# A change to a kernel

A Trainium2 kernel in raw Bass. Each change is traced through the code before it is run; then its result is given, and at the end why.

## The inputs

From the reference program:

~~~python
kernel_name = 'mk_recurrent_d4_jaxref_r8_ff26d2'
~~~

The reference program's inputs, by name, type and shape:

~~~text
L0_attn_x: float32 [2, 1024, 128]
L0_attn_Wq: float32 [128, 1024]
L0_attn_bq: float32 [1024]
L0_attn_Wk: float32 [128, 256]
L0_attn_bk: float32 [256]
L0_attn_Wv: float32 [128, 256]
L0_attn_bv: float32 [256]
L0_attn_Wo: float32 [1024, 128]
L0_attn_bo: float32 [128]
L0_ffn_Wr: float32 [128, 8]
L0_ffn_W1: float32 [8, 128, 512]
L0_ffn_b1: float32 [8, 512]
L0_ffn_W2: float32 [8, 512, 128]
L0_ffn_b2: float32 [8, 128]
L1_attn_W_K: float32 [16, 64, 128]
L1_attn_W_Q: float32 [16, 64, 128]
L1_attn_W_V: float32 [16, 64, 128]
L1_attn_W_O: float32 [128, 1024]
L1_ffn_Wr: float32 [128, 8]
L1_ffn_Wg: float32 [8, 128, 64]
L1_ffn_Wu: float32 [8, 128, 64]
L1_ffn_Wd: float32 [8, 64, 128]
L1_ffn_Sg: float32 [128, 128]
L1_ffn_Su: float32 [128, 128]
L1_ffn_Sd: float32 [128, 128]
L1_ffn_expert_bias: float32 [8]
L2_attn_w_qkv: float32 [128, 1536]
L2_attn_b_qkv: float32 [1536]
L2_attn_w_fc: float32 [512, 128]
L2_attn_b_fc: float32 [128]
L2_attn_gamma: float32 [128]
L2_attn_beta: float32 [128]
L2_ffn_w1_w: float32 [512, 128]
L2_ffn_w1_s: float32 [512]
L2_ffn_w2_w: float32 [512, 128]
L2_ffn_w2_s: float32 [512]
L2_ffn_h1_w: float32 [512, 512]
L2_ffn_h1_s: float32 [512]
L2_ffn_h2_w: float32 [512, 512]
L2_ffn_h2_s: float32 [512]
L2_ffn_w3_w: float32 [128, 512]
L2_ffn_w3_s: float32 [128]
L3_attn_Wq: float32 [128, 1024]
L3_attn_Wkv: float32 [128, 64]
L3_attn_null_kv: float32 [64]
L3_attn_Wout: float32 [1024, 128]
L3_ffn_Wr: float32 [128, 8]
L3_ffn_br: float32 [8]
L3_ffn_W1: float32 [8, 128, 512]
L3_ffn_b1: float32 [8, 512]
L3_ffn_W2: float32 [8, 512, 128]
L3_ffn_b2: float32 [8, 128]
~~~

## The kernel

This version passes the check below. Parts that the changes do not touch are left out, as marked.

~~~python
import numpy as np
import concourse.bass as bass
from concourse import mybir
from contextlib import ExitStack
F = mybir.dt.float32
FR = mybir.dt.float32r
BF = mybir.dt.bfloat16
U32 = mybir.dt.uint32
I32 = mybir.dt.int32
ALU = mybir.AluOpType
AF = mybir.ActivationFunctionType
X = mybir.AxisListType.X
# ... lines 13 to 21 left out
PIECES = {0: (("Wq", 0, 512, "wq"), ("Wq", 512, 512, "wq"), ("Wq_rot", 0, 512, "rq"), ("Wq_rot", 512, 512, "rq"),
# ... lines 23 to 31 left out
    def wait_ge(self, sem, count):
        if count > self.passed.get(sem.name, 0):
            self.eng.wait_ge(sem, count)
            self.passed[sem.name] = count
# ... lines 36 to 38 left out
    def mark(self, ins):
        ins.then_inc(self.sem, 1)
        self.n += 1
    def settle(self):
        self.stream.wait_ge(self.sem, self.n)
BANKS = {"xT": ("misc", 1), "rt_p": ("aux", 1), "rt_t": ("aux", 1), "rt_off": ("aux", 1), "rt_t2": ("aux", 1),
         "rt_rows": ("aux", 1), "bis": ("aux", 1), "bis_room": ("aux", 1), "bis_off": ("aux", 1),
         "q": ("aux", 1), "k": ("aux", 1), "max": ("aux", 1), "rows": ("aux", 1), "sn": ("aux", 1), "v": ("aux", 1),
         "score": ("score", 2), "pv0": ("pv", 1), "close": ("aux", 1), "out": ("aux", 1),
         "cols": ("tr", 1), "up": ("up", 1), "down": ("dn", 1),
# ... lines 49 to 55 stand in the diff
FAMILY = {k: "rt_v" for k in ("rt_w", "rt_sm", "rt_sm2", "rt_top", "rt_pn", "rt_scan", "rt_slot", "slots", "rt1_a", "rt1_b",
                              "rt3_a", "bis0", "bis_n", "bis_d", "bis_end", "bis_in", "bis_slot")}
FAMILY.update({"f2g": "f2t", "f2h": "f2t", "ln1": "ln", "aln1": "ln"})
class Order:
    def __init__(self):
        self.items, self.place, self.kinds, self.step = [], {}, {}, {}
        self.bank, self.turn, self.taken, self.fills, self.held = {}, {}, [0] * 8, [0] * 8, {}
    def add(self, *item):
        kind = item[0]
        self.kinds[kind] = self.kinds.get(kind, 0) + 1
        assert item not in self.place, item
        self.place[item] = self.kinds[kind]
        self.items.append(item)
        self.held = {b: until for b, until in self.held.items() if until != item}
        fam = FAMILY.get(kind)
        if kind == "f2h" and item[1]:
            fam = None
        if fam:
            self.kinds[fam] = self.step[item] = self.kinds.get(fam, 0) + 1
        name = kind if kind not in FIRST else kind + "0" if item[FIRST[kind]] == 0 else None
        if name in BANKS:
            pool, n = BANKS[name]
            if kind in ("q", "k") and item[1] == 0:
                n = 2
            got = []
            for _ in range(n):
                turn = self.turn.setdefault(pool, list(POOLS[pool]))
                b = next(x for x in turn if x not in self.held)
# ... lines 84 to 90 stand in the diff
            self.bank[item] = got
    def extend(self, items):
        for it in items:
            self.add(*it)
    def nth(self, *item):
        return self.place[item]
# ... lines 97 to 100 left out
def kv_of(L, h):
    return {0: h // 4, 1: h, 3: 0}[L]
# ... lines 103 to 137 stand in the diff
    od.add("kqz", L)
    if L == 3:
# ... lines 140 to 189 stand in the diff
    out = [[("rt_w", L)]] + [[("rt_p", L, g)] for g in range(4)]
# ... lines 191 to 199 left out
        return out
# ... lines 201 to 211 stand in the diff
    od.extend([("ew", L, 0), ("eld", L), ("xrows", L, 1), ("ew", L, 1), ("esplit", L, 0), ("xrows", L, 2), ("cols", L, 0), ("ew", L, 2)])
# ... lines 213 to 282 left out
        for it in att[:2]:
            od.extend(it)
        att = att[2:]
        for it in ffn[:1]:
# ... lines 287 to 300 left out
    od = Order()
# ... lines 302 to 326 left out
    od = whole_order()
# ... lines 328 to 330 left out
def memory(nc, ctx):
    uid = [0]
    def sb(stack, name, shape, dt=F):
        uid[0] += 1
        return stack.enter_context(nc.sbuf_tensor(f"{name}_{uid[0]}", shape, dt))
# ... lines 336 to 339 left out
    m.xh, m.xl = sb(ctx, "xh", [128, T]), sb(ctx, "xl", [128, T])
    m.ident = sb(ctx, "ident", [128, 128])
    m.maskQ = sb(ctx, "maskQ", [128, 512])
    m.ones = sb(ctx, "ones", [128, 64])
# ... lines 344 to 350 left out
    m.R, m.A, m.E = {}, {}, {}
# ... lines 352 to 365 left out
        r.S, r.kept, r.fidx, r.trash = (sb(stack, n, [128, NT, 2]) for n in ("S", "kept", "fidx", "trash"))
# ... lines 367 to 372 left out
        return r
# ... lines 374 to 380 stand in the diff
        if L == 0:
            a.rq = sb(stack, "rqh", [128, 1024]), sb(stack, "rql", [128, 1024])
            a.rk = sb(stack, "rkh", [128, 256]), sb(stack, "rkl", [128, 256])
# ... lines 384 to 390 stand in the diff
        a.wo = sb(stack, "wo", [128, 8, 128])
        a.qA, a.qB = ([sb(stack, f"q{n}{i}", [128, 512]) for i in range(6)] for n in "AB")
        a.kA, a.kB = ([sb(stack, f"k{n}{i}", [128, 1024]) for i in range(KV[L])] for n in "AB")
        a.vt = sb(stack, "vt", [128, 8, nv])
# ... lines 395 to 406 stand in the diff
    def experts(stack, L):
# ... lines 408 to 425 left out
        f.sel, f.selr = sb(stack, "sel", [8, 4, 128]), sb(stack, "selr", [8, 4, 128])
# ... lines 427 to 450 left out
    for L in (0, 1, 3):
# ... lines 452 to 465 left out
    m.bank = [ctx.enter_context(nc.psum_tensor(f"P{i}", [128, 512], F)) for i in range(8)]
    return m
def signals(nc, ctx):
    s = Box()
    def one(name):
        return ctx.enter_context(nc.semaphore(name))
    def some(name, n):
        return [one(f"{name}{i}") for i in range(n)]
    s.phase = one("phase")
    s.full, s.free = some("full", 8), some("free", 8)
# ... lines 476 to 495 stand in the diff
    s.f_in, s.u_in, s.t_in, s.a2_in, s.a2w_in, s.h_in = one("f_in"), some("u_in", 2), some("t_in", 2), one("a2_in"), some("a2w_in", 3), one("h_in")
    return s
class Plan:
    def __init__(self, od, s):
        self.od, self.s = od, s
        self.chunks = [(L, b, p, c) for L in ATT for b in range(2) for p in range(8) for c in range(2)]
        self.first = {L: min(i for i, ch in enumerate(self.chunks) if ch[0] == L) for L in ATT}
        self.rt = [it for it in od.items if it[0] in ("q", "k") and it[1] == 0]
        self.tiles = {L: [it for it in od.items if it[0] == "score" and it[1] == L] for L in ATT}
        self.parts = {it: i for L in ATT for i, it in enumerate(self.tiles[L])}
        self.heads, used = {}, [0] * 4
        self.k_act, self.k_vec, n, v = {}, {}, 0, 0
        for it in od.items:
            if it[0] == "k" and it[4] == 0:
                L, b, kp = it[1:4]
                for h in [2 * kp, 2 * kp + 1] if L != 3 else [0]:
                    slot = b if L == 3 else h % 4
                    self.heads[L, b, h] = slot, used[slot]
# ... lines 514 to 533 stand in the diff
    def filled(self, *item):
        b, _, f = self.od.bank[item][-1]
        return self.s.full[b], f
# ... lines 537 to 545 stand in the diff
    def q_slot(self, L, b, p, c):
# ... lines 547 to 553 stand in the diff
        return [2 * kp, 2 * kp + 1] if L != 3 else [0]
    def k_before(self, L, b, h):
        slot, use = self.heads[L, b, h]
        for (l, bb, hh), (sl, u) in self.heads.items():
# ... lines 558 to 560 left out
def tensor_program(nc, m, s, pl):
    od, P = pl.od, nc.tensor
    w = Stream(P)
    def mm(out, lhs, rhs, start, stop):
        return P.matmul(out, lhs, rhs, start=start, stop=stop)
    def mm3(out, lh, ll, rh, rl, start, stop):
        mm(out, lh.bitcast(FR), rh.bitcast(FR), start, False)
        mm(out, ll.bitcast(FR), rh.bitcast(FR), False, False)
        return mm(out, lh.bitcast(FR), rl.bitcast(FR), False, stop)
    def run(eng):
        phase = 0
        for item in od.items:
# ... lines 573 to 606 left out
            elif kind == "v":
# ... lines 608 to 614 left out
                mm3(ps[:, 0:wv], m.xh[:, rows], m.xl[:, rows], a.wv[0][:, o:o + wv], a.wv[1][:, o:o + wv], True, True).then_inc(s.full[b], 1)
            elif kind == "sn":
                a = m.A[3]
                w.wait_ge(s.null_v, 1)
# ... lines 619 to 640 stand in the diff
            elif kind == "rows":
# ... lines 642 to 649 stand in the diff
                wide = width(c, kt)
                ww = max(wide, 256)
                w.wait_ge(s.kqz, od.nth("kqz", L))
                if L == 0:
                    w.wait_ge(s.q_lo, od.nth("qlo", L, bb, p, c))
                else:
                    w.wait_ge(*pl.emptied("q", L, bb, p, c))
                for r in range(2):
# ... lines 658 to 672 stand in the diff
                    w.wait_ge(s.free[b], uses)
                    mm(st[:, 512 - ww:512], l1.bitcast(FR), a.qA[2 * slot + r][:, 512 - ww:512].bitcast(FR), True, False)
                    mm(st[:, 512 - ww:512], l2.bitcast(FR), a.qB[2 * slot + r][:, 512 - ww:512].bitcast(FR), False, True).then_inc(s.full[b], 1)
            elif kind == "pv":
# ... lines 677 to 682 left out
                for r in range(2):
                    hv = kv_of(L, 2 * p + r) * 64
                    if ("sel",) + k in od.place:
                        w.wait_ge(s.sel, od.nth("sel", *k))
# ... lines 687 to 713 stand in the diff
                t.then_inc(s.full[b], 1)
# ... lines 715 to 915 left out
def scalar_program(nc, m, s, pl):
    od, S = pl.od, nc.scalar
    w = Stream(S)
    own = Own(w, s.act)
    def run(eng):
        phase = 0
        for item in od.items:
# ... lines 923 to 946 left out
            elif kind == "xT":
# ... lines 948 to 950 left out
                if L == 2:
                    w.wait_ge(*pl.filled("f1u", g, 4))
                if L == 3:
                    w.wait_ge(*pl.filled("f2g", g, 3))
                    w.wait_ge(*pl.filled("a2v", g // 2, 3, 1))
# ... lines 956 to 967 stand in the diff
            elif kind == "qhi":
# ... lines 969 to 980 left out
            elif kind == "khi":
# ... lines 982 to 989 left out
                for r, h in enumerate(pl.key_heads(L, kp)):
                    old = pl.k_before(L, bb, h)
                    if old:
# ... lines 993 to 1001 stand in the diff
                w.wait_ge(s.full[b], f)
                if bb:
                    w.wait_ge(s.pv, od.nth("pv", L, 0, 7, 1, kts(L, 1)[-1]))
                S.copy(m.A[L].vt[:, n, o:o + wide], ps[:, 0:wide]).then_inc(s.free[b], 1)
            elif kind == "rows":
# ... lines 1007 to 1009 left out
                if i >= 2:
# ... lines 1011 to 1017 stand in the diff
                wide = width(c, kt)
                w.wait_ge(s.w_lo, od.nth("wsp", L, len(PIECES[L]) - 1))
                for r in range(2):
                    b, _, f = od.bank[item][r]
# ... lines 1022 to 1041 stand in the diff
                S.copy(m.wrh[:].bitcast(FR), m.R[L].wr[:]).then_inc(s.rt_wh, 1)
# ... lines 1043 to 1209 left out
def gpsimd_program(nc, m, s, pl, d, xgd, yd):
    od, G = pl.od, nc.gpsimd
    w = Stream(G)
    own = Own(w, s.pool)
    def run(eng):
        phase = 0
        for item in od.items:
# ... lines 1217 to 1230 left out
            elif kind == "sel":
# ... lines 1232 to 1234 left out
                eb, ek, _ = od.bank["score", L, bb, p, c, kt][1]
# ... lines 1236 to 1242 stand in the diff
                wide = width(c, kt)
                sl, old = slice(512 - wide, 512), pl.earlier(L, bb, p, c, 2)
                for r in range(2):
# ... lines 1246 to 1251 left out
                    if kt == 1:
# ... lines 1253 to 1256 left out
                        if wide < 512:
# ... lines 1258 to 1264 stand in the diff
                r = m.R[L]
# ... lines 1266 to 1289 left out
                                ALU.add).then_inc(s.resid, 1)
# ... lines 1291 to 1297 stand in the diff
    ov = out.rearrange("b (n p) d -> p (b n) d", p=128)
# ... lines 1299 to 1302 left out
    def run(eng):
        phase = 0
        for item in od.items:
# ... lines 1306 to 1354 left out
            elif kind == "qhi":
# ... lines 1356 to 1358 left out
                w.wait_ge(s.q_hi, 2 * n)
                Y.dma_start(a.qA[2 * slot + 1][0:64, :], a.qA[2 * slot + 1][64:128, :]).then_inc(s.q_dma[2 * slot + 1], 16)
            elif kind == "khi":
# ... lines 1362 to 1370 stand in the diff
                a, (slot, _) = m.A[L], pl.q_slot(*k)
                row = a.mrow[pl.chunk(*k) % 2]
                w.wait_ge(s.kqz, od.nth("kqz", L))
                w.wait_ge(*pl.emptied("rows", *k))
# ... lines 1375 to 1380 stand in the diff
                Y.dma_start(m.stage[i][:, 0:src.shape[1]], src).then_inc(s.early[i], 16)
# ... lines 1382 to 1453 left out
def vector_program(nc, m, s, pl):
    od, V = pl.od, nc.vector
    w = Stream(V)
    own = Own(w, s.vec)
    def chain(ins):
        own.mark(ins)
        own.settle()
# ... lines 1461 to 1467 left out
    def run(eng):
        phase = 0
        for item in od.items:
# ... lines 1471 to 1571 left out
            elif kind == "klo":
# ... lines 1573 to 1580 left out
                for r, h in enumerate(hs):
# ... lines 1582 to 1589 stand in the diff
                        V.tensor_tensor(a.kA[slot][64:128, cs].bitcast(FR), src[64 * r:64 * r + 64, :], a.kA[slot][0:64, cs],
                                        ALU.subtract).then_inc(done, 1)
            elif kind == "v" and k[0] == 0:
                L, bb, n, o = k
# ... lines 1594 to 1599 left out
            elif kind == "max":
                L, bb, p, c, r, i, part = k
                n = pl.chunk(L, bb, p, c)
                wide = 128 * (i + 1) if part == c else 512
# ... lines 1604 to 1644 stand in the diff
                ld, y = a.rd
                b, _, _ = od.bank[("close",) + k][0]
                w.wait_ge(s.inv, od.nth("close", *k))
# ... lines 1648 to 1692 left out
            elif kind == "rt_top":
# ... lines 1694 to 1708 left out
                else:
                    w.wait_ge(s.rt_v, od.step["rt_top", L, 2])
                    chain(V.tensor_copy(r.ixf[:], r.ix8[:, :, 0:2]))
                    for kk in range(2):
                        ins = V.tensor_tensor(r.oh[:, :, kk, :], m.iota[:].unsqueeze(1).broadcast_to([128, NT, 8]),
# ... lines 1714 to 1873 left out
            elif kind == "comb":
# ... lines 1875 to 1877 left out
                for t in range(4):
                    n = 4 * g + t
                    w.wait_ge(s.c_act, 4 * od.nth(*item) - 3 + t)
                    ins = V.scalar_tensor_tensor(out=m.xf[:, n, :], in0=buf[:, t, :], scalar=m.wk[:, n, 1:2], in1=m.xf[:, n, :],
# ... lines 1882 to 1994 left out
def build_in(nc, d, out, od, ctx):
    m, s = memory(nc, ctx), signals(nc, ctx)
# ... lines 1997 to 2008 stand in the diff
    col = lambda v: c(v.reshape(-1, 128).T)
    rows = lambda v: c(np.broadcast_to(v.reshape(1, -1), (128, v.size)))
# ... lines 2011 to 2016 left out
    for L in (0, 3):
# ... lines 2018 to 2057 left out
    sel = np.zeros((8, 4, 128), np.float32)
# ... lines 2059 to 2061 left out
    inv = (np.float32(1.0) / np.float32(10000.0) ** (np.arange(0, 64, 2, dtype=np.float32) / np.float32(64))).astype(np.float32)
# ... lines 2063 to 2081 left out
~~~

## The check

Each version is built for the chip and then run in the instruction-level simulator with its race detector on. The run must end, and the outputs must be finite and agree with the reference within bounds. A version can fail by a data race, a semaphore race, a deadlock, NaN or inf, wrong values, a read of memory that it has not written, or a refusal by the build. The simulator fills memory that was never written with NaN and refuses most reads of bytes that still belong to an earlier tile.

## Change 1, to the kernel above

~~~diff
--- before.py
+++ after.py
@@ -49,7 +49,7 @@
          "f1g": ("f1", 1), "f1u": ("f1", 1), "f1w": ("f1", 1), "f1d": ("f1d", 1),
          "a2qk": ("big", 1), "a2v": ("big", 1), "a2s0": ("a2s", 1), "a2o": ("big", 1), "a2f0": ("a2f", 1),
          "f2g": ("f2", 2), "f2h": ("f2", 1), "f2d0": ("f2d", 1)}
-HELD = {"close": "div", "q": "qlo", "k": "klo"}
+HELD = {"close": "div",  "q": "qlo", "k": "klo"}
 FIRST = {"pv": 5, "a2s": 2, "a2f": 3, "f2d": 2}
 POOLS = {"aux": (4, 5, 6, 2), "score": (0, 1), "pv": (3, 7), "misc": (3, 7), "up": (0, 1, 2, 3), "dn": (4, 5), "tr": (6, 7),
          "f1": (0, 1, 2, 4, 5), "f1d": (6,), "big": (0, 1, 2), "a2s": (3,), "a2f": (7,), "f2": (4, 5), "f2d": (6,)}
@@ -84,7 +84,7 @@
                 turn.remove(b)
                 turn.append(b)
                 if kind in HELD and (kind == "close" or item[1] != 0):
-                    self.held[b] = (HELD[kind],) + item[1:]
+                    self.held[b] = ("dsum" if kind == "close" and item[1] == 3 else HELD[kind],) + item[1:]
                 self.fills[b] += kind != "pv"
                 got.append((b, self.taken[b], self.fills[b]))
                 self.taken[b] += 1
@@ -103,35 +103,21 @@
 def k_groups(L):
     return {0: ((0, 0), (1, 4)), 1: tuple((p, p) for p in range(8)), 3: ((0, 0),)}[L]
 def width(c, kt):
-    return 512 if kt == 8 else min(512, 512 * (c + 1) - 128 * kt)
+    return min(512, 512 * (c + 1) - 128 * kt)
 def kts(L, c):
-    return list(range(4 * c + 4)) + ([8] if L == 3 else [])
-def prepare(L, b, p):
-    lag = 0.025 if L == 0 else 0.0
-    kp = [g for g, at in k_groups(L) if at == p]
-    out = []
-    for c, at in enumerate((0.0, 0.32)):
-        out += [(at, ("q", L, b, p, c)), (at + 0.03 + lag, ("qhi", L, b, p, c)), (at + 0.045 + lag, ("qlo", L, b, p, c))]
-        if L == 0:
-            out.append((at + 0.02, ("radd", L, "q", b, p, c)))
-        if kp:
-            at += 0.03 if L != 0 else 0.08
-            out += [(at, ("k", L, b, kp[0], c)), (at + 0.03 + lag, ("khi", L, b, kp[0], c)), (at + 0.045 + lag, ("klo", L, b, kp[0], c))]
-            if L == 0:
-                out.append((at + 0.02, ("radd", L, "k", b, kp[0], c)))
-        at += 0.14 + lag
-        if c == 0:
-            units = [("max", L, b, p, 0, r, i, 0) for i in range(4) for r in range(2)]
-            end = at + 0.25
-            out.append((end + 0.06, ("rows", L, b, p, 0)))
-        else:
-            units = [("max", L, b, p, 1, r, i, part) for part in range(2) for i in range(4) for r in range(2)]
-            end = 1.0
-        out += [(at + (end - at) * (n // 2 * 2) / len(units), it) for n, it in enumerate(units)]
-    if L == 3:
-        out.append((1.02, ("mxc", L, b, p, 1)))
-    out.append((1.08, ("rows", L, b, p, 1)))
-    return sorted(out, key=lambda e: e[0])
+    return list(range(4 * c + 4))
+ROUNDS = ((0, 0), (0, 2), (1, 0), (1, 2), (1, 4), (1, 6))
+def project(L, kind, b, p, c):
+    out = [(kind, L, b, p, c)]
+    if L == 0:
+        out.append(("radd", L, kind, b, p, c))
+    return out + [(kind + "hi", L, b, p, c), (kind + "lo", L, b, p, c)]
+def row_items(L, b, p, c):
+    return ([("mxc", L, b, p, c), ("mxe", L, b, p, c)] if L == 3 else []) + [("rows", L, b, p, c)]
+def maxima(L, b, p):
+    first = [[("max", L, b, p, 0, r, i, 0) for i in h for r in range(2)] for h in ((0, 1), (2, 3))]
+    second = [[("max", L, b, p, 1, r, i, part) for i in h for r in range(2)] for part in range(2) for h in ((0, 1), (2, 3))]
+    return first + second
 def value_items(L, b):
     return [("v", L, b, n, o) for o in range(0, NV[L], 512) for n in range(8)]
 def attention_order(od, L, behind):
@@ -140,50 +126,90 @@
         od.add("null", L)
         od.add("sn", L)
     jobs = [(b, p) for b in range(2) for p in range(8)]
-    for _, it in prepare(L, 0, 0):
-        od.add(*it)
-    od.extend(value_items(L, 0))
     behind = list(behind)
-    pending, todo, waiting, slot = [], [], [], 0
-    def weigh(it):
-        od.add("pv", *it)
-        if it[4] == kts(L, it[3])[-1]:
-            pending.extend([(slot + 1, ("close",) + it[:4]), (slot + 2, ("div",) + it[:4]), (slot + 4, ("out",) + it[:4])])
+    def keys(j):
+        return [g for g, at in k_groups(L) if at == jobs[j][1]] if j < 16 else []
+    def side():
+        if behind:
+            od.extend(behind.pop(0))
+    b, p = jobs[0]
+    vals = value_items(L, b)
+    quarter = len(vals) // 4
+    for c in range(2):
+        od.extend(project(L, "q", b, p, c) + project(L, "k", b, keys(0)[0], c) + vals[:quarter])
+        del vals[:quarter]
+    groups = maxima(L, b, p)
+    od.extend(groups[0] + vals[:quarter] + groups[1] + vals[quarter:] + groups[2] + row_items(L, b, p, 0) + groups[3] + groups[4])
+    if L == 3:
+        od.add("nrd", L, b, p, 0)
+    od.extend(groups[5])
+    late = []
     for j, (b, p) in enumerate(jobs):
-        if j < 15:
-            todo = sorted(todo + [(j + at, it) for at, it in prepare(L, *jobs[j + 1])], key=lambda e: e[0])
-        steps = [(c, kt) for c in range(2) for kt in kts(L, c)]
-        cost = [0.8 + 2.0 * width(c, kt) / 512 for c, kt in steps]
-        if j and p == 0:
-            while waiting:
-                weigh(waiting.pop(0)[1])
-            od.extend(value_items(L, b))
-        for s, (c, kt) in enumerate(steps):
-            while c == 1 and kt == 0 and any(it[0] == "rows" and it[1:] == (L, b, p, 1) for _, it in todo):
-                od.add(*todo.pop(0)[1])
-            od.add("score", L, b, p, c, kt)
-            waiting.append((slot, (L, b, p, c, kt)))
-            for part in range(2):
-                now = j + (sum(cost[:s]) + cost[s] * (part + 1) / 2) / sum(cost)
-                while todo and todo[0][0] < now:
-                    od.add(*todo.pop(0)[1])
-                if j and behind:
-                    od.extend(behind.pop(0))
-                if not part:
-                    while waiting and slot - waiting[0][0] >= 2:
-                        weigh(waiting.pop(0)[1])
-                    if 4 * c <= kt < 8:
-                        od.add("sel", L, b, p, c, kt)
-                    for due in [x for x in pending if x[0] <= slot]:
-                        pending.remove(due)
-                        od.add(*due[1])
-            slot += 1
-        while todo and j < 15 and any(it[1] == L and it[0] in ("q", "max") or it[0] == "rows" and it[4] == 0 for _, it in todo):
-            od.add(*todo.pop(0)[1])
-    while waiting:
-        weigh(waiting.pop(0)[1])
-    for _, it in sorted(pending, key=lambda e: e[0]):
-        od.add(*it)
+        for r, (c, kt) in enumerate(ROUNDS):
+            nxt = jobs[j + 1] if j < 15 else None
+            after = []
+            def score(kt):
+                od.add("score", L, b, p, c, kt)
+                if kt >= 4 * c:
+                    od.add("sel", L, b, p, c, kt)
+                if kt:
+                    od.add("add", L, b, p, c, kt)
+            score(kt)
+            if j:
+                side()
+            if r == 0 and nxt:
+                od.extend(project(L, "q", *nxt, 0))
+                if keys(j + 1):
+                    pr = project(L, "k", nxt[0], keys(j + 1)[0], 0)
+                    od.extend(pr[:-2])
+                    after = pr[-2:]
+            if r == 1:
+                rows = row_items(L, b, p, 1)
+                od.extend(rows[:-1])
+                after = rows[-1:]
+                if j == 8:
+                    od.extend(value_items(L, 1))
+            if r == 2 and L == 3:
+                od.add("nrd", L, b, p, 1)
+            if r == 2 and nxt:
+                od.extend(project(L, "q", *nxt, 1))
+            if r == 3 and j:
+                od.add("out", L, *jobs[j - 1], 1)
+            if r == 4 and nxt:
+                if keys(j + 1):
+                    pr = project(L, "k", nxt[0], keys(j + 1)[0], 1)
+                    od.extend(pr[:-2])
+                    after = pr[-2:]
+                rows = row_items(L, *nxt, 0)
+                od.extend(rows[:-1])
+                after = after + rows[-1:]
+            if r == 5 and L == 3 and nxt:
+                od.add("nrd", L, *nxt, 0)
+            if r == 5:
+                od.add("out", L, b, p, 0)
+            if j:
+                side()
+            score(kt + 1)
+            od.extend(after)
+            if j:
+                side()
+            closed = (jobs[j - 1] + (1,)) if r == 1 and j else (b, p, 0) if r == 3 else None
+            if closed:
+                od.add("close", L, *closed)
+                if L == 3:
+                    od.add("dsum", L, *closed)
+            od.extend(late)
+            late = [("pv", L, b, p, c, kt), ("pv", L, b, p, c, kt + 1)]
+            if r == 0 and j:
+                od.extend(maxima(L, b, p)[5])
+            elif r and nxt:
+                od.extend(maxima(L, *nxt)[r - 1])
+            if closed:
+                od.add("div", L, *closed)
+            if j:
+                side()
+    od.extend(late)
+    od.extend([(k, L, 1, 7, 1) for k in ("close", "dsum", "div", "out") if L == 3 or k != "dsum"])
     for items in behind:
         od.extend(items)
 def router_order(L):
@@ -201,11 +227,11 @@
     if L == 3:
         out += [[("rt3_a", L)], [], [("rt_t", L, 0)], [], [("bis0", L)]]
         for bit in range(29, -1, -1):
-            out += [[("bis_n", L, bit)], [], [("bis", L, bit)], [], [("bis_d", L, bit)]]
+            out += [[("bis_n", L, bit)], [], [], [("bis", L, bit)], [], [("bis_d", L, bit)]]
         out += [[("bis_end", L)], [], [("bis_room", L)], [], [("bis_in", L)], [], [("bis_off", L)], [], [("bis_slot", L)], [],
                 [("rt_t2", L, 0)], [], [("slots", L)], []]
     for i in range(32):
-        out += [[("disp", L, i)], [], [], []]
+        out += [[("disp", L, i)], [], []]
     return out
 def expert_order(od, L):
     n, per = UNITS[L], UNITS[L] // 8
@@ -374,7 +400,7 @@
     def attention(stack, L):
         a = Box()
         nk, nv = NK[L], NV[L]
-        a.pr = [sb(stack, f"pr{i}", [128, 2, 512]) for i in range(5 if L == 3 else 4)]
+        a.pr = [sb(stack, f"pr{i}", [128, 2, 512]) for i in range(4)]
         a.wq = sb(stack, "wqh", [128, 1024]), sb(stack, "wql", [128, 1024])
         a.wk = sb(stack, "wkh", [128, nk]), sb(stack, "wkl", [128, nk])
         a.wv = a.wk if L == 3 else (sb(stack, "wvh", [128, nv]), sb(stack, "wvl", [128, nv]))
@@ -384,7 +410,6 @@
             a.cosT, a.sinT = sb(stack, "cosT", [128, 1024]), sb(stack, "sinT", [128, 1024])
             a.bcol, a.bv, a.bo = sb(stack, "bcol", [128, 20]), sb(stack, "bv", [128, 256]), sb(stack, "bo", [128, 128])
             a.rt = [[sb(stack, f"rt{i}{j}", [128, 512]) for j in range(2)] for i in range(3)]
-            a.khb = sb(stack, "khb", [128, 512])
         a.split = {"wq": a.wq, "wk": a.wk, "wv": a.wv}
         if L == 0:
             a.split.update(rq=a.rq, rk=a.rk)
@@ -395,12 +420,12 @@
         a.acc = [sb(stack, f"acc{i}", [128, 512]) for i in range(4)]
         a.z = [sb(stack, f"z{i}", [128, 512]) for i in range(2)]
         a.rd = [sb(stack, f"rd{i}", [128, 512]) for i in range(2)]
-        a.mx = [sb(stack, f"mx{i}", [128, 2, 2, 4]) for i in range(2)]
-        a.mrow = [sb(stack, f"mr{i}", [8, 128]) for i in range(2)]
+        a.mx = [sb(stack, f"mx{i}", [128, 40 if L == 3 else 16]) for i in range(2)]
+        a.mrow = [sb(stack, f"mr{i}", [40 if L == 3 else 8, 128]) for i in range(2)]
         if L == 3:
             a.nulr, a.ncol = sb(stack, "nulr", [128, 64]), sb(stack, "ncol", [128, 128])
-            a.nA, a.nB = sb(stack, "nA", [128, 128]), sb(stack, "nB", [128, 128])
-            a.vnul, a.one0 = sb(stack, "vnul", [128, 64]), sb(stack, "one0", [128, 64])
+            a.nr = [sb(stack, f"nr{i}", [128, 512]) for i in range(2)]
+            a.Ul, a.Ut = sb(stack, "Ul", [128, 16]), sb(stack, "Ut", [128, 16])
             a.U, a.Us, a.sn = sb(stack, "U", [128, 16]), sb(stack, "Us", [128, 16]), sb(stack, "sn", [128, NT, 16])
             a.tmpu = sb(stack, "tmpu", [128, 16, 64])
         return a
@@ -476,20 +501,21 @@
     s.pv = one("pv")
     s.vec = one("vec_step")
     s.const, s.w_lo, s.eps, s.shift, s.xn_v = one("const"), one("w_lo"), one("eps"), one("shift"), one("xn_v")
-    s.k_lo, s.q_lo, s.mxc = one("k_lo"), one("q_lo"), one("mxc")
+    s.k_lo, s.q_lo, s.mxc, s.z3 = one("k_lo"), one("q_lo"), one("mxc"), one("z3")
+    s.mxe, s.n_out, s.n_in = one("mxe"), one("n_out"), some("n_in", 2)
     s.null_v, s.rt_v, s.rt_id, s.xup, s.comb = one("null_v"), one("rt_v"), one("rt_id"), one("xup"), one("comb")
     s.e_lo, s.e_to, s.f1_lo, s.f2_hs, s.f2_lo = one("e_lo"), one("e_to"), one("f1_lo"), one("f2_hs"), one("f2_lo")
     s.a2_lo, s.a2_sub, s.a2_att = one("a2_lo"), one("a2_sub"), one("a2_att")
     s.act = one("act_step")
     s.w_hi, s.root, s.xn_a, s.x_hi = one("w_hi"), one("root"), one("xn_a"), one("x_hi")
-    s.q_hi, s.k_hi, s.inv, s.null_a = one("q_hi"), one("k_hi"), one("inv"), one("null_a")
+    s.q_hi, s.k_hi, s.inv = one("q_hi"), one("k_hi"), one("inv")
     s.rt_wh, s.rt_exp, s.xs, s.c_act, s.silu = one("rt_wh"), one("rt_exp"), one("xs"), one("c_act"), one("silu")
     s.e_hi, s.e_x, s.f1_hi, s.f2_hi, s.f2_act, s.a2_hi, s.a2_exp = (
         one("e_hi"), one("e_x"), one("f1_hi"), one("f2_hi"), one("f2_act"), one("a2_hi"), one("a2_exp"))
     s.pool, s.kqz, s.radd, s.sel, s.acc, s.ab0, s.resid = one("pool_step"), one("kqz"), one("radd"), one("sel"), one("acc"), one("ab0"), one("resid")
     s.x_in, s.const_in, s.rt_in, s.a_in, s.w_raw = some("x_in", 4), one("const_in"), one("rt_in"), one("a_in"), some("w_raw", 7)
     s.zx, s.zy = {0: one("zx0"), 3: one("zx3")}, {0: one("zy0"), 3: one("zy3")}
-    s.q_dma, s.k_dma = some("q_dma", 6), [some(f"k_dma{i}_", 2) for i in range(4)]
+    s.q_dma, s.k_dma = some("q_dma", 6), {i: some(f"k_dma{i}_", 2) for i in (0, 2)}
     s.disp, s.x_rows0, s.x_rows = some("disp", 2), one("x_rows0"), some("x_rows_", 4)
     s.early, s.e_in, s.w1_in, s.w2_in, s.y_out = some("early", 2), one("e_in"), some("w1_in", 3), some("w2_in", 5), some("y_out", 4)
     s.rows_in, s.out = some("rows_in", 4), some("out", 4)
@@ -514,20 +540,15 @@
                     used[slot] += 1
             if it[0] == "khi":
                 self.k_act[it[1:]] = n
-                n += {0: 3, 1: 2, 3: 1}[it[1]]
+                n += {0: 4, 1: 3, 3: 2}[it[1]]
             if it[0] == "klo":
                 self.k_vec[it[1:]] = v
                 v += {0: 2, 1: 1, 3: 0}[it[1]]
-        self.merged, n = {}, 0
-        for it in od.items:
-            if it[0] == "mxc":
-                n += 1
-                self.merged[it[1:]] = n
         self.adds, n = {}, 0
         for it in od.items:
-            if it[0] == "pv" and 0 < it[5] < 8:
+            if it[0] == "add":
                 n += 2
-                self.adds[it] = n
+                self.adds[it[1:]] = n
     def emptied(self, *item):
         b, k, _ = self.od.bank[item][-1]
         return self.s.free[b], k + 1
@@ -537,9 +558,18 @@
     def chunk(self, L, b, p, c):
         return chunk_no(L, b, p, c)
     def largest(self, L, b, p, c):
-        if (L, b, p, c) in self.merged:
-            return self.s.mxc, self.merged[L, b, p, c]
+        if L == 3:
+            return self.s.mxe, self.od.nth("mxe", L, b, p, c)
         return self.emptied("max", L, b, p, c, 1, 3, c)
+    def weighed(self, L, b, p, c):
+        if L == 3:
+            return self.s.z3, self.od.nth("div", L, b, p, c) - self.od.nth("div", 3, 0, 0, 0) + 1
+        return self.emptied("pv", L, b, p, c, 0)
+    def key_copies(self, L, b, p, r, part):
+        h = kv_of(L, 2 * p + r)
+        kp = h // 2 if L != 3 else 0
+        at = h - self.key_heads(L, kp)[0]
+        return self.k_act[L, b, kp, part] + {0: 2 * at + 1 + r, 1: 1 + 2 * r, 3: 1 + r}[L]
     def earlier(self, L, b, p, c, n):
         i = chunk_no(L, b, p, c) - n
         return self.chunks[i] if i >= self.first[L] else None
@@ -547,7 +577,7 @@
         i = chunk_no(L, b, p, c)
         return i % 3, i // 3
     def tile_slot(self, L, b, p, c, kt):
-        n = 5 if L == 3 else 4
+        n = 4
         i = self.parts["score", L, b, p, c, kt]
         return i % n, self.tiles[L][i - n][1:] if i >= n else None
     def key_heads(self, L, kp):
@@ -619,22 +649,18 @@
                 w.wait_ge(*pl.emptied("xT", 3, 3))
                 w.wait_ge(s.free[b], uses)
                 for n in range(NT):
-                    t = mm(ps[:, n * 16:n * 16 + 16], m.xh[:, n * 128:n * 128 + 128].bitcast(FR), a.U[:].bitcast(FR), True, True)
+                    sl = slice(n * 128, n * 128 + 128)
+                    t = mm3(ps[:, n * 16:n * 16 + 16], m.xh[:, sl], m.xl[:, sl], a.U[:], a.Ul[:], True, True)
                 t.then_inc(s.full[b], 1)
             elif kind == "max":
                 L, bb, p, c, r, i, part = k
                 a, (slot, _) = m.A[L], pl.q_slot(L, bb, p, c)
                 h = kv_of(L, 2 * p + r)
-                ks, kuse = pl.heads[L, bb, h]
-                rows, keys = slice(64 * r, 64 * r + 64), (a.kA, a.kB)[r][ks]
+                rows, keys = slice(64 * r, 64 * r + 64), (a.kA, a.kB)[r][pl.heads[L, bb, h][0]]
                 wide = 128 * (i + 1) if part == c else 512
                 ww = max(wide, 256)
                 w.wait_ge(s.q_hi, 2 * od.nth("qhi", L, bb, p, c) - 1 + r)
-                if r == 0:
-                    kp = h // 2 if L != 3 else 0
-                    w.wait_ge(s.k_hi, pl.k_act[L, bb, kp, part] + 1 + (h - pl.key_heads(L, kp)[0]))
-                else:
-                    w.wait_ge(s.k_dma[ks][part], 16 * kuse + 16)
+                w.wait_ge(s.k_hi, pl.key_copies(L, bb, p, r, part))
                 w.wait_ge(s.free[b], uses)
                 mm(ps[:, 0:ww], a.qA[2 * slot + r][rows, i * 128:i * 128 + 128].bitcast(FR),
                    keys[rows, part * 512:part * 512 + ww].bitcast(FR), True, True).then_inc(s.full[b], 1)
@@ -642,8 +668,8 @@
                 L, bb, p, c = k
                 w.wait_ge(*pl.largest(*k))
                 w.wait_ge(s.free[b], uses)
-                mx = m.A[L].mx[pl.chunk(*k) % 2]
-                P.transpose(ps[0:8, 0:128], mx[:, 0].rearrange("p r i -> p (r i)"), m.ident[:]).then_inc(s.full[b], 1)
+                cols = 40 if L == 3 else 8
+                P.transpose(ps[0:cols, 0:128], m.A[L].mx[pl.chunk(*k) % 2][:, 0:cols], m.ident[:]).then_inc(s.full[b], 1)
             elif kind == "score":
                 L, bb, p, c, kt = k
                 a, (slot, use) = m.A[L], pl.q_slot(L, bb, p, c)
@@ -658,15 +684,14 @@
                     h = kv_of(L, 2 * p + r)
                     ks, kuse = pl.heads[L, bb, h]
                     kp = h // 2 if L != 3 else 0
-                    if kt < 8:
-                        l1, l2 = a.kA[ks][:, kt * 128:kt * 128 + 128], a.kB[ks][:, kt * 128:kt * 128 + 128]
-                        if L == 0:
-                            w.wait_ge(s.k_lo, pl.k_vec[L, bb, kp, kt // 4] + 2)
-                        else:
-                            w.wait_ge(*pl.emptied("k", L, bb, kp, kt // 4))
+                    l1, l2 = a.kA[ks][:, kt * 128:kt * 128 + 128], a.kB[ks][:, kt * 128:kt * 128 + 128]
+                    if L == 0:
+                        w.wait_ge(s.k_lo, pl.k_vec[L, bb, kp, kt // 4] + 2)
+                    else:
+                        w.wait_ge(*pl.emptied("k", L, bb, kp, kt // 4))
+                    w.wait_ge(s.k_hi, pl.k_act[L, bb, kp, kt // 4] + {0: 4, 1: 3, 3: 2}[L])
+                    if L == 1 and r == 0:
                         w.wait_ge(s.k_dma[ks][kt // 4], 16 * kuse + 16)
-                    else:
-                        l1, l2 = a.nA[:], a.nB[:]
                     b, uses, _ = od.bank[item][r]
                     st = m.bank[b]
                     w.wait_ge(s.q_dma[2 * slot + r], 32 * use + 32)
@@ -687,27 +712,23 @@
                     else:
                         eb, ek, _ = od.bank["score", L, bb, p, c, kt][r]
                         w.wait_ge(s.free[eb], ek + 1)
-                    t = mm(m.bank[b][64 * r:64 * r + 64, 512 - wide:512], a.vt[:, kt, hv:hv + 64] if kt < 8 else a.vnul[:],
+                    t = mm(m.bank[b][64 * r:64 * r + 64, 512 - wide:512], a.vt[:, kt, hv:hv + 64],
                            a.pr[slot][:, r, 512 - wide:512], kt == 0, kt == kts(L, c)[-1])
                 t.then_inc(s.pv, 1)
             elif kind == "close":
                 L, bb, p, c = k
                 a = m.A[L]
-                w.wait_ge(s.acc, pl.adds[("pv",) + k + (4 * c + 3,)])
+                w.wait_ge(s.acc, pl.adds[k + (4 * c + 3,)])
                 w.wait_ge(s.free[b], uses)
                 for r in range(2):
-                    t = mm(ps[64 * r:64 * r + 64, :], m.ones[:], a.acc[2 * (pl.chunk(*k) % 2) + r][:], True, L != 3)
-                if L == 3:
-                    slot, _ = pl.tile_slot(L, bb, p, c, 8)
-                    for r in range(2):
-                        t = mm(ps[64 * r:64 * r + 64, :], a.one0[:], a.pr[slot][:, r, :], False, True)
+                    t = mm(ps[64 * r:64 * r + 64, :], m.ones[:], a.acc[2 * (pl.chunk(*k) % 2) + r][:], True, True)
                 t.then_inc(s.full[b], 1)
             elif kind == "out":
                 L, bb, p, c = k
                 a = m.A[L]
                 z = a.z[pl.chunk(*k) % 2]
                 w.wait_ge(s.a_in, {0: 16 * 6, 1: 16 * 7, 3: 16 * 10}[L])
-                w.wait_ge(*pl.emptied("pv", L, bb, p, c, 0))
+                w.wait_ge(*pl.weighed(*k))
                 w.wait_ge(s.free[b], uses)
                 for n in range(4):
                     t = mm(ps[:, n * 128:n * 128 + 128], z[:, n * 128:n * 128 + 128], a.wo[:, p, :], True, True)
@@ -956,12 +977,6 @@
                 S.copy(m.xh[:, sl].bitcast(FR), ps[:]).then_inc(s.x_hi, 1)
             elif kind == "kqz":
                 S.preload_act_table_set("natural_log_exp_and_others")
-            elif kind == "null":
-                a = m.A[3]
-                w.wait_ge(s.a_in, 16 * 10)
-                own.mark(S.copy(a.nA[:].bitcast(FR), a.ncol[:]))
-                own.settle()
-                S.copy(a.nB[:].bitcast(FR), a.nA[:]).then_inc(s.null_a, 1)
             elif kind == "sn":
                 w.wait_ge(s.full[b], f)
                 S.copy(m.A[3].sn[:].rearrange("p n h -> p (n h)"), ps[:, 0:256]).then_inc(s.free[b], 1)
@@ -993,9 +1008,8 @@
                         w.wait_ge(*pl.filled(*old))
                     slot = pl.heads[L, bb, h][0]
                     S.copy(a.kA[slot][0:64, cs].bitcast(FR), src[64 * r:64 * r + 64, :]).then_inc(s.k_hi, 1)
-                    if L == 0 and r == 1:
-                        w.wait_ge(s.k_lo, pl.k_vec[k])
-                        S.copy(a.khb[64:128, :].bitcast(FR), src[64:128, :]).then_inc(s.k_hi, 1)
+                    if L != 1 or r == 1:
+                        S.copy(a.kB[slot][64:128, cs].bitcast(FR), src[64 * r:64 * r + 64, :]).then_inc(s.k_hi, 1)
             elif kind == "v" and k[0] != 0:
                 L, bb, n, o = k
                 wide = min(512, NV[L] - o)
@@ -1011,7 +1025,16 @@
                     slot, use = (i - 2) % 3, (i - 2) // 3
                     for r in range(2):
                         w.wait_ge(s.q_dma[2 * slot + r], 32 * use + 32)
-                S.mul(m.A[L].mrow[i % 2][:], ps[0:8, 0:128], -1.0).then_inc(s.free[b], 1)
+                row = m.A[L].mrow[i % 2]
+                if L == 3:
+                    if i - 2 >= pl.first[3]:
+                        w.wait_ge(s.n_out, 16 * od.nth("rows", *pl.chunks[i - 2]) - 16 * (od.nth("rows", 3, 0, 0, 0) - 1))
+                    S.copy(row[32:40, :], ps[32:40, 0:128])
+                S.mul(row[0:8, :], ps[0:8, 0:128], -1.0).then_inc(s.free[b], 1)
+            elif kind == "mxe":
+                mx = m.A[3].mx[pl.chunk(*k) % 2]
+                w.wait_ge(s.mxc, od.nth("mxc", *k))
+                S.activation(mx[:, 32:40], mx[:, 16:24], AF.Exp, scale=0.125).then_inc(s.mxe, 1)
             elif kind == "score":
                 L, bb, p, c, kt = k
                 a, (slot, old) = m.A[L], pl.tile_slot(*k)
@@ -1022,20 +1045,22 @@
                     w.wait_ge(s.full[b], f)
                     if old:
                         w.wait_ge(s.pv, od.nth("pv", *old))
-                        if old[4] == 8:
-                            w.wait_ge(*pl.filled("close", *old[:4]))
-                        else:
-                            w.wait_ge(s.acc, pl.adds[("pv",) + old[:4] + (max(old[4], 1),)])
+                        w.wait_ge(s.acc, pl.adds[old[:4] + (max(old[4], 1),)])
                     S.activation(a.pr[slot][:, r, 512 - wide:512], m.bank[b][:, 512 - wide:512], AF.Exp, scale=0.125).then_inc(s.free[b], 1)
-            elif kind == "close":
+            elif kind == "close" and k[0] != 3 or kind == "div" and k[0] == 3:
                 L, bb, p, c = k
                 a, old = m.A[L], pl.earlier(*k, 1)
-                w.wait_ge(s.full[b], f)
+                if L == 3:
+                    w.wait_ge(*pl.emptied("close", *k))
+                    src = a.rd[0]
+                else:
+                    w.wait_ge(s.full[b], f)
+                    src = ps
                 if old:
-                    w.wait_ge(*pl.emptied("pv", *old, 0))
-                own.mark(S.activation(a.rd[0][:], ps[:], AF.Ln))
+                    w.wait_ge(*pl.weighed(*old))
+                own.mark(S.activation(a.rd[1][:], src[:], AF.Ln))
                 own.settle()
-                S.activation(a.rd[1][:], a.rd[0][:], AF.Exp, scale=-1.0).then_inc(s.inv, 1)
+                S.activation(a.rd[1][:], a.rd[1][:], AF.Exp, scale=-1.0).then_inc(s.inv, 1)
             elif kind == "rt_w":
                 L, = k
                 w.wait_ge(s.rt_in, {0: 16 * 5, 1: 16 * 7, 3: 16 * 13}[L])
@@ -1236,7 +1261,7 @@
                 w.wait_ge(s.free[eb], ek + 1)
                 tile = m.A[L].pr[slot][:, :, o:o + 128]
                 G.affine_select(tile, tile, [[0, 2], [1, 128]], ALU.is_ge, 0.0, 0, -1).then_inc(s.sel, 1)
-            elif kind == "pv" and 0 < k[4] < 8:
+            elif kind == "add":
                 L, bb, p, c, kt = k
                 a, (slot, _) = m.A[L], pl.tile_slot(*k)
                 first, _ = pl.tile_slot(L, bb, p, c, 0)
@@ -1258,7 +1283,7 @@
                             G.tensor_copy(acc[:, 0:512 - wide], p0[:, 0:512 - wide])
                         G.tensor_tensor(acc[:, sl], p0[:, sl], pt[:, sl], ALU.add).then_inc(s.acc, 1)
                     else:
-                        w.wait_ge(s.acc, pl.adds[item] - 3 + r)
+                        w.wait_ge(s.acc, pl.adds[k] - 3 + r)
                         G.tensor_tensor(acc[:, sl], acc[:, sl], pt[:, sl], ALU.add).then_inc(s.acc, 1)
             elif kind == "disp":
                 L, i = k
@@ -1291,7 +1316,7 @@
     return run
 def y_count(L, u):
     return 48 * (u // 4 + 1 + (0 if L == 0 else 4))
-def sync_program(nc, m, s, pl, d, out, xgd, yd):
+def sync_program(nc, m, s, pl, d, out, xgd, yd, nd):
     od, Y = pl.od, nc.sync
     w = Stream(Y)
     xv = d["x"].rearrange("b (n p) d -> p (b n) d", p=128)
@@ -1362,9 +1387,9 @@
                 L, bb, kp, c = k
                 a, cs = m.A[L], slice(c * 512, c * 512 + 512)
                 w.wait_ge(s.kqz, od.nth("kqz", L))
-                for r, h in enumerate(pl.key_heads(L, kp)):
-                    slot = pl.heads[L, bb, h][0]
-                    w.wait_ge(s.k_hi, pl.k_act[k] + r + 1)
+                if L == 1:
+                    slot = pl.heads[L, bb, 2 * kp][0]
+                    w.wait_ge(s.k_hi, pl.k_act[k] + 1)
                     Y.dma_start(a.kB[slot][64:128, cs], a.kA[slot][0:64, cs]).then_inc(s.k_dma[slot][c], 16)
             elif kind == "rows":
                 L, bb, p, c = k
@@ -1375,6 +1400,17 @@
                 for r in range(2):
                     Y.dma_start(a.qB[2 * slot + r][0:1, :].rearrange("o (i n) -> o i n", n=128),
                                 row[4 * r:4 * r + 4, :]).then_inc(s.q_dma[2 * slot + r], 16)
+                if L == 3:
+                    Y.dma_start(nd[pl.chunk(*k) - pl.first[3]], row[32:40, :]).then_inc(s.n_out, 16)
+            elif kind == "nrd":
+                L, bb, p, c = k
+                i, old = pl.chunk(*k) - pl.first[3], pl.earlier(*k, 2)
+                w.wait_ge(s.n_out, 16 * od.nth("rows", *k) - 16 * (od.nth("rows", 3, 0, 0, 0) - 1))
+                if old:
+                    w.wait_ge(*pl.emptied("pv", *old, 0))
+                for r in range(2):
+                    src = nd[i, 4 * r:4 * r + 4, :].rearrange("i n -> (i n)").unsqueeze(0).broadcast_to([64, 512])
+                    Y.dma_start(m.A[3].nr[i % 2][64 * r:64 * r + 64, :], src).then_inc(s.n_in[i % 2], 16)
             elif kind == "early":
                 L, i = k
                 src = (d["L1_G"][:, 0:512], d["L1_G"][:, 512:640])[i] if L == 1 else d[f"L{L}_W1"][i]
@@ -1582,8 +1618,8 @@
                     slot = pl.heads[L, bb, h][0]
                     done = s.k_lo if L == 0 or r < len(hs) - 1 else s.free[b]
                     if L == 0 and r == 1:
-                        w.wait_ge(s.k_hi, n + 3)
-                        V.tensor_tensor(a.kA[slot][64:128, cs].bitcast(FR), src[64:128, :], a.khb[64:128, :],
+                        w.wait_ge(s.k_hi, n + 4)
+                        V.tensor_tensor(a.kA[slot][64:128, cs].bitcast(FR), src[64:128, :], a.kB[slot][64:128, cs],
                                         ALU.subtract).then_inc(done, 1)
                     else:
                         w.wait_ge(s.k_hi, n + 1 + r)
@@ -1604,41 +1640,61 @@
                 w.wait_ge(s.full[b], f)
                 if n >= 2:
                     w.wait_ge(*pl.filled("rows", *pl.chunks[n - 2]))
-                mx = m.A[L].mx[n % 2]
+                mx, j = m.A[L].mx[n % 2], 4 * r + i
                 if part < c:
-                    V.reduce_max(mx[:, 1, r, i:i + 1], ps[:, 0:wide], X).then_inc(s.free[b], 1)
+                    V.reduce_max(mx[:, 8 + j:9 + j], ps[:, 0:wide], X).then_inc(s.free[b], 1)
                     continue
-                if L == 3:
-                    w.wait_ge(*pl.emptied("sn", 3))
-                    least = m.A[3].sn[:, bb * 8 + 4 * c + i, 2 * p + r:2 * p + r + 1]
-                elif c:
+                if c:
                     w.wait_ge(*pl.emptied("max", L, bb, p, c, r, i, 0))
-                    least = mx[:, 1, r, i:i + 1]
+                    least = mx[:, 8 + j:9 + j]
                 else:
                     least = -3e38
                 V.tensor_tensor_reduce(ps[:, 0:wide], ps[:, 0:wide], m.maskQ[:, 512 - wide:512], 1.0, least, ALU.add, ALU.max,
-                                       mx[:, 0, r, i:i + 1]).then_inc(s.free[b], 1)
+                                       mx[:, j:j + 1]).then_inc(s.free[b], 1)
             elif kind == "mxc":
                 L, bb, p, c = k
-                mx = m.A[L].mx[pl.chunk(*k) % 2]
+                mx = m.A[3].mx[pl.chunk(*k) % 2]
+                big, dif = (mx[:, o:o + 8].rearrange("p (h n) -> p h n", h=2) for o in (0, 16))
+                null = m.A[3].sn[:, bb * 8 + 4 * c:bb * 8 + 4 * c + 4, 2 * p:2 * p + 2].rearrange("p n h -> p h n")
                 w.wait_ge(*pl.emptied("max", L, bb, p, c, 1, 3, c))
-                V.tensor_tensor(mx[:, 0], mx[:, 0], mx[:, 1], ALU.max).then_inc(s.mxc, 1)
+                w.wait_ge(*pl.emptied("sn", 3))
+                chain(V.tensor_tensor(big, big, null, ALU.max))
+                V.tensor_tensor(dif, null, big, ALU.subtract).then_inc(s.mxc, 1)
             elif kind == "null":
                 a = m.A[3]
+                for t in a.mx:
+                    own.mark(V.memset(t[:], 0.0))
                 w.wait_ge(s.a_in, 16 * 10)
-                w.wait_ge(s.null_a, 1)
-                V.tensor_tensor(a.nA[64:128, :].bitcast(FR), a.ncol[64:128, :], a.nA[64:128, :], ALU.subtract)
-                chain(V.memset(a.nB[0:64, :], 0.0))
-                V.memset(a.nB[0:1, :], 1.0)
-                V.memset(a.vnul[:], 0.0)
-                chain(V.memset(a.one0[:], 0.0))
-                V.memset(a.one0[0:1, :], 1.0)
-                V.tensor_copy(a.vnul[0:1, :], a.nulr[0:1, :])
                 w.wait_ge(s.w_hi, od.nth("wsp", 3, 1))
-                chain(V.tensor_tensor(a.tmpu[:], a.wq[0][:].rearrange("p (h j) -> p h j", j=64),
-                                      a.nulr[:].unsqueeze(1).broadcast_to([128, 16, 64]), ALU.mult))
-                chain(V.reduce_sum(a.Us[:], a.tmpu[:], X))
-                V.tensor_copy(a.U[:].bitcast(FR), a.Us[:]).then_inc(s.null_v, 1)
+                w.wait_ge(s.w_lo, od.nth("wsp", 3, 1))
+                for half, to in zip(a.wq, (a.Us, a.Ut)):
+                    chain(V.tensor_tensor(a.tmpu[:], half[:].rearrange("p (h j) -> p h j", j=64),
+                                          a.nulr[:].unsqueeze(1).broadcast_to([128, 16, 64]), ALU.mult))
+                    chain(V.reduce_sum(to[:], a.tmpu[:], X))
+                chain(V.tensor_tensor(a.Us[:], a.Us[:], a.Ut[:], ALU.add))
+                chain(V.tensor_copy(a.U[:].bitcast(FR), a.Us[:]))
+                V.tensor_tensor(a.Ul[:].bitcast(FR), a.Us[:], a.U[:], ALU.subtract).then_inc(s.null_v, 1)
+            elif kind == "dsum":
+                L, bb, p, c = k
+                a, i, old = m.A[3], pl.chunk(*k) - pl.first[3], pl.earlier(*k, 2)
+                b, _, f = od.bank[("close",) + k][0]
+                w.wait_ge(s.full[b], f)
+                w.wait_ge(s.n_in[i % 2], 32 * (i // 2 + 1))
+                V.tensor_tensor(a.rd[0][:], m.bank[b][:], a.nr[i % 2][:], ALU.add).then_inc(s.free[b], 1)
+                b, _, _ = od.bank["pv", L, bb, p, c, 0][0]
+                w.wait_ge(s.pv, od.nth("pv", L, bb, p, c, kts(L, c)[-1]))
+                if old:
+                    w.wait_ge(*pl.filled("out", *old))
+                V.scalar_tensor_tensor(out=a.z[i % 2][:], in0=a.nr[i % 2][:], scalar=a.ncol[:, 0:1], in1=m.bank[b][:],
+                                       op0=ALU.mult, op1=ALU.add).then_inc(s.free[b], 1)
+            elif kind == "div" and k[0] == 3:
+                a = m.A[3]
+                z, (ld, y) = a.z[pl.chunk(*k) % 2], a.rd
+                w.wait_ge(s.inv, od.nth("close", *k))
+                w.wait_ge(*pl.emptied("pv", *k, 0))
+                chain(V.scalar_tensor_tensor(out=ld[:], in0=ld[:], scalar=-1.0, in1=y[:], op0=ALU.mult, op1=ALU.mult))
+                chain(V.scalar_tensor_tensor(out=y[:], in0=ld[:], scalar=2.0, in1=y[:], op0=ALU.add, op1=ALU.mult))
+                V.tensor_tensor(z[:], z[:], y[:], ALU.mult).then_inc(s.z3, 1)
             elif kind == "div":
                 L, bb, p, c = k
                 a, old = m.A[L], pl.earlier(*k, 2)
@@ -1997,12 +2053,13 @@
     pl = Plan(od, s)
     xgd = {L: nc.dram_tensor(f"xg{L}", (r + 2 * T, D + 1), F, kind="Internal").ap() for L, r in ROWS.items()}
     yd = {L: nc.dram_tensor(f"yd{L}", (2 * T + r, D), F, kind="Internal").ap() for L, r in ROWS.items()}
+    nd = nc.dram_tensor("null_share", (32, 8, 128), F, kind="Internal").ap()
     block = ctx.enter_context(nc.Block())
     block.tensor(tensor_program(nc, m, s, pl))
     block.scalar(scalar_program(nc, m, s, pl))
     block.vector(vector_program(nc, m, s, pl))
     block.gpsimd(gpsimd_program(nc, m, s, pl, d, xgd, yd))
-    block.sync(sync_program(nc, m, s, pl, d, out, xgd, yd))
+    block.sync(sync_program(nc, m, s, pl, d, out, xgd, yd, nd))
 def _layout(a):
     c = np.ascontiguousarray
     rot = lambda w: c(w.reshape(w.shape[:-1] + (-1, 2, 32))[..., ::-1, :].reshape(w.shape))
~~~

### Trace

**Step 1. Hunks.**
- HELD: spacing only. An L3 `close` bank is now held until `dsum`.
- `width`, `kts`: the null tile kt=8 is gone. `prepare` is replaced by `project`, `row_items`, `maxima`.
- `attention_order`: rounds of two tiles, `late` pvs, new items `add`, `mxe`, `nrd`, `dsum`.
- `router_order`: list spacing.
- Memory: `pr` is 4 everywhere, `khb` is gone, `mx` is [128,40] or [128,16], `mrow` is [40,128] in L3, and `nr`, `Ul`, `Ut` are new.
- Semaphores: `z3`, `mxe`, `n_out`, `n_in` are added and `null_a` removed. `k_dma` becomes `{i: ... for i in (0, 2)}`.
- Plan: `k_act` steps 4/3/2, `adds` keyed by `add`, `weighed`, `key_copies`.
- PE: `sn` by mm3, `max` waits `k_hi`, transposes of 40 columns, score waits, `close`, `out`.
- ACT: copies into `kB`, `mrow` 32:40, `mxe`, Ln/Exp on `div` in L3.
- Pool: adds move to `add`.
- SP: key DMA only in L1, null row to `nd`, `nrd`.
- DVE: `klo`, `max`, `mxc`, `null`, `dsum`, `div`.
- Build: `nd` is a DRAM tensor of 32x8x128.

**Step 2. Held banks and the pv lag.** Could `dsum` precede the last `pv` of its chunk? In round 0 of job j, `late` emits kt 6,7 of (j-1,1). Round 1 then adds `close`, `dsum` for it. For (j,0), kt 2,3 come from round 1 and are emitted at the end of round 2, and `close` is in round 3. The tail emits `late` before its four items. The `dsum` item releases the held bank each time. The order is sound.

**Step 3. Slots of `pr`.** Round r writes tiles 2r and 2r+1 and needs tiles 2r-4 and 2r-3. Their pvs are emitted at the end of round r-1. The ACT waits are `s.pv` for old and `pl.adds[old[:4] + (max(old[4], 1),)]`. Keys `it[1:]` are five-tuples, matching `pl.adds[k + (4 * c + 3,)]` in `close`. For kt=2, `pl.adds[k] - 3 + r` with adds=4 gives 1 and 2, which are kt=1's two increments. The indices agree.

**Step 4. `mx` and `rows` in L3.** Does the transpose read unwritten bytes? `V.memset(t[:], 0.0)` in `null` covers all 40 columns, including 24:32 and 8:16 for c=0; the marks are settled by the next `chain`. Columns 16:24 come from `mxc`, columns 32:40 from `mxe` after `s.mxc`, and PE waits on `s.mxe`. The 40x128 output fits one bank, and the slice 32:40 starts on a quadrant. Nothing unwritten is read.

**Step 5. DRAM null share.** Can two `n_out` DMAs fill one count? Between rows(i) and rows(i+1) there is always `nrd`(i), on the same SP stream: the first after groups 4, then rounds 2 and 5. It waits for the full `n_out` count of rows(i), so only one is in flight. For `n_in[i % 2]`, `nrd`(i+2) waits for `emptied("pv", old)`, incremented by `dsum`(i), which waited for 32*(i//2+1). `nd` index i runs 0 to 31. The broadcast repeats only the source. This path is ordered.

**Step 6. Key copies.** ACT order in L0 is kA(r0), kB(r0), kA(r1), kB(r1). `key_copies` gives 2*at+1+r, which matches. In L1 it is kA(r0), kA(r1), kB(r1), and 1+2r gives 1 and 3. In L3 it is kA, kB, giving 1 and 2.

DVE `klo` waits `n + 1 + r` outside L0's r=1. In L1, r=1 waits n+2, and its subtract increments `s.free[b]` as the last head. The third ACT copy, `a.kB[slot][64:128, cs]` from `src[64 * r:64 * r + 64, :]`, still reads that PSUM bank; its increment is n+3. In L3 the single subtract waits n+1 and frees the bank while copy n+2 reads the same rows. Nothing printed orders the next PE write of the bank after that copy. ACT and DVE may also read one bank and quadrant together, which the Trainium skill's PSUM page calls a collision. Lines 1573 to 1580 are left out, but the printed waits do not cover it. This is a possible race, and its overlap depends on timing.

**Step 7. The key DMA count.** Does the count waited for match the DMAs issued? The issuer is now
`if L == 1:` ... `Y.dma_start(a.kB[slot][64:128, cs], a.kA[slot][0:64, cs]).then_inc(s.k_dma[slot][c], 16)`.
The wait is
`if L == 1 and r == 0: w.wait_ge(s.k_dma[ks][kt // 4], 16 * kuse + 16)`.

`kuse` comes from `self.heads[L, b, h] = slot, used[slot]`, with `self.heads, used = {}, [0] * 4` set once before the loop over all `od.items`. By hand for slot 0:
- L0, b=0, h=0: kuse 0, used becomes 1.
- L0, b=1, h=0: kuse 1, used becomes 2.
- L1, b=0, h=0: kuse 2.

L0 has four heads through `k_groups(0)`, so slots 0 to 3 each reach 2. Before the change, L0 issued its own DMAs for both batches: 32 on each `k_dma`, and the L1 head's own made 48. Now L0 issues none.

The first L1 score, ("score",1,0,0,0,0) with r=0, has ks=0 and waits for `k_dma[0][0]` >= 48. Before it, only kp=0 has been copied, so the value is 16.

**Step 8. Can later DMAs fill it?** Slot 0 in L1 is used by h=0, 4, 8, 12, that is kp=0, 2, 4, 6. Value 48 needs kp=4's DMA. That waits for `k_hi` of khi(kp=4), which needs ("k",1,0,4,0) from PE. PE emits that item in job 3, round 0, behind the score where it is stopped. PE runs its items in order, so the cycle is PE on `k_dma`, SP on `k_hi`, ACT on PE's bank. No printed line clears `k_dma`. `Stream.passed` and the global `chunk_no` counts assume semaphores that only grow. The stall does not depend on timing.

**Step 9. Remaining places.** Ln/Exp in L3: `a.rd[0]` is written by `dsum` and read after `emptied("close")`, and `a.rd[1]` is guarded by `weighed(old)` on `z3`. `z3` is 1 for the first L3 div if no other div falls between. `dsum`(next) overwrites rd[0] on DVE after div(k)'s last chained read. `scalar_tensor_tensor` in `dsum` has one PSUM tensor. L0 `klo` waits n+4 for kB. These close.

**Step 10. Weighing.** Two faults stand. The bank freed before the last ACT key copy is a possible race in L1 and L3. The `k_dma` count, 16 present against 48 wanted, stops PE at the first L1 score on every schedule. The forecast is a hang there, with the race as the runner-up.

Verdict before the run: it deadlocks (chance of passing: 3 in 100).

### Result

The version failed with a data race.

~~~text
PsumBankConflict: PSUM bank conflict (core 0): DVE READ(P6) and the earlier Activation READ(P6) both use PSUM bank 6, partitions 64-95, and nothing orders them: the earlier instruction is Activation instruction #768 and engine DVE is only synchronized with Activation instructions through #767.
Prior Instruction I-14595 : ACT TensorCopy out=[dt.float32r@kB1_183_set+65536:[[1024, 64], [1, 512]]] in=[dt.float32@P6_set+32768:[[512, 64], [1, 512]]]  update:S[k_hi]++1
Current Instruction I-20903 : DVE TensorTensor wait:S[k_hi]>=34 out=[dt.float32r@kA1_179_set+65536:[[1024, 64], [1, 512]]] in=[dt.float32@P6_set+32768:[[512, 64], [1, 512]], dt.float32@kA1_179_set:[[1024, 64], [1, 512]]] op=AluOpType.subtract  update:S[free6]++1
~~~

## Trying a fix

Step 6 found it: `S[k_hi]>=34` is n + 2 with n = 32, while the `kB1` copy, Activation #768, is increment 35 on P6. L1 needs 1 + 2 * r, L3 needs 2. Step 7's `k_dma` base, two L0 uses never issued, is mended too.

~~~diff
--- before.py
+++ after.py
@@ -692,5 +692,5 @@
                     w.wait_ge(s.k_hi, pl.k_act[L, bb, kp, kt // 4] + {0: 4, 1: 3, 3: 2}[L])
                     if L == 1 and r == 0:
-                        w.wait_ge(s.k_dma[ks][kt // 4], 16 * kuse + 16)
+                        w.wait_ge(s.k_dma[ks][kt // 4], 16 * (kuse - pl.heads[1, 0, ks][1]) + 16)
                     b, uses, _ = od.bank[item][r]
                     st = m.bank[b]
@@ -1623,5 +1623,5 @@
                                         ALU.subtract).then_inc(done, 1)
                     else:
-                        w.wait_ge(s.k_hi, n + 1 + r)
+                        w.wait_ge(s.k_hi, n + (2 if L == 3 else 1 + 2 * r))
                         V.tensor_tensor(a.kA[slot][64:128, cs].bitcast(FR), src[64 * r:64 * r + 64, :], a.kA[slot][0:64, cs],
                                         ALU.subtract).then_inc(done, 1)
~~~

DVE now reads P6 only after both ACT copies of those partitions, so its `free6` increment also covers them; no ACT copy waits for that DVE item, so no cycle arises. With the L1 base subtracted, the first `k_dma[0][0]` wait is 16, which kp=0 supplies, and each reuse adds 16. L0 keeps n + 1 for r=0. The remaining risk is a second fault in the L3 null path, which the first run never reached. Chance of passing: 77 in 100.

The patched version passed the check.

The run confirms that both hunks together pass; it was not run on a chip. The new `k_hi` counts cure the fault: the subtract follows the last ACT copy of the partitions it reads. They give up only the overlap of that subtract with the added `kB` copy in L1 and L3. The `k_dma` hunk was tested only together with the other, so no run shows the hang itself. The lines that set `src` are left out. The message shows that it is P6 in L1; that it is PSUM in L3 too, and that L0 may keep n + 1 for r=0 although its added `kB` copy reads the same rows of `src`, rests on those lines and on the passing run.

## Why change 1 failed

Two engines may not access one PSUM bank and quadrant together, reads included: the message and the Trainium skill's PSUM page give this rule. Before the change L1 had two ACT copies and L3 one, so `n + 1 + r` named the last reader. The page measured ScalarE-read with VectorE-read raising `PSUM_COLLISION`, with mostly wrong data. A chip is harmed when the reads overlap, which is likely because ACT goes on to the copy as DVE is released.

The trace in hindsight. Step 10 went wrong. Step 6 had found the exact pair, but called it "a possible race, and its overlap depends on timing", and step 10 ranked it below the hang. A missing order needs no actual overlap to be reported: the message reports the pair because "nothing orders them".

The printed order also decided it. The opening `od.extend(project(L, "q", b, p, c) + project(L, "k", b, keys(0)[0], c) + vals[:quarter])` places the first L1 `klo` before any L1 score, so DVE meets the conflict before PE can stall. Step 6 put in no value for n.

Steps 7 and 8 recount correctly: 16 present against 48 wanted. No run reached that hang. The patched version lacks it by the same count, since it subtracts `pl.heads[1, 0, ks][1]`, which turns 48 into 16.

To carry over. When a copy out of a PSUM bank is added on one engine, recount the semaphore value that any other engine reading or writing the same bank and quadrant waits for. Rank an unordered pair by where its items stand in program order, not by the chance of overlap.
